# A change to a kernel

A Trainium2 kernel in Tile for eight cores. Each change is traced through the code before it is run; then its result is given, and at the end why.

## The inputs

From the reference program:

~~~python
kernel_name = 'mk_adaln_d1_jaxref_r8_7c14a1'
~~~

The reference program's inputs, by name, type and shape, before any split over the cores:

~~~text
L0_attn_x: bfloat16 [8, 512, 128]
L0_attn_A: bfloat16 [64, 64]
L0_attn_Bw: bfloat16 [64, 128]
L0_attn_Bb: bfloat16 [64]
L0_attn_Cw: bfloat16 [128, 64]
L0_attn_Cb: bfloat16 [128]
L0_attn_Dw: bfloat16 [128, 128]
L0_attn_Db: bfloat16 [128]
L0_attn_W_ih: bfloat16 [384, 128]
L0_attn_b_ih: bfloat16 [384]
L0_attn_W_hh: bfloat16 [384, 128]
L0_attn_b_hh: bfloat16 [384]
L0_attn_proj_w: bfloat16 [128, 128]
L0_attn_proj_b: bfloat16 [128]
L0_attn_gate_w: bfloat16 [2, 128]
L0_attn_gate_b: bfloat16 [2]
L0_ffn_gate_w: bfloat16 [8, 128]
L0_ffn_w1: bfloat16 [8, 128, 512]
L0_ffn_b1: bfloat16 [8, 512]
L0_ffn_w2: bfloat16 [8, 512, 128]
L0_ffn_b2: bfloat16 [8, 128]
L0_c: bfloat16 [8, 128]
L0_wmod: bfloat16 [128, 768]
~~~

## The kernel

This version passes the check below.

~~~python
from contextlib import ExitStack
from concourse import mybir
import concourse.bass as bass
from concourse.masks import make_identity
F32 = mybir.dt.float32
BF = mybir.dt.bfloat16
F16 = mybir.dt.float16
I32 = mybir.dt.int32
AF = mybir.ActivationFunctionType
ALU = mybir.AluOpType
AX = mybir.AxisListType
ET = mybir.EngineType
CORES = ("core_a", "core_b", "hbm")
T = 512
D = 128
NG = 13
WU = 64
C = 8
NJ = 32
TOL_G = 2.0 ** -5
TOL_S = 2.0 ** -4
def input_shard_spec():
    return {"L0_attn_x": (CORES, None, None), "L0_c": (CORES, None)}
def kernel(tc, ins, outs):
    nc = tc.nc
    out = outs[0]
    g = lambda n: ins["L0_attn_" + n]
    te, ve, se, gp, sy = nc.tensor, nc.vector, nc.scalar, nc.gpsimd, nc.sync
    with ExitStack() as ctx:
        cp = ctx.enter_context(tc.tile_pool(name="const", bufs=1))
        wk = ctx.enter_context(tc.tile_pool(name="work", bufs=2))
        pp = ctx.enter_context(tc.tile_pool(name="psum", bufs=1, space=bass.MemoryType.PSUM))
        def bank(tag, shape, dt=F32):
            return pp.tile(shape, dt, name=tag, tag=tag)
        def toks(i, off=0):
            lo = off + 256 * (i // 2) + i % 2
            return slice(lo, lo + 255, 2)
        def load(eng, name, shape, src):
            t = cp.tile(shape, BF, name=name)
            dst = t[:].rearrange("p (a b) d -> p a (b d)", b=2) if name == "x" else t[:]
            eng.dma_start(out=dst, in_=src)
            return t
        eps = cp.tile([128, 1], F32, name="eps")
        ve.memset(eps[:], 1e-5)
        tiny = cp.tile([128, 1], F32, name="tiny")
        se.activation(tiny[:], eps[:], AF.Ln)
        x = load(sy, "x", [128, 4, D], ins["L0_attn_x"][0].rearrange("(a p b) d -> p a b d", p=128, b=2).rearrange("p a b d -> p a (b d)"))
        wmod = load(gp, "wmod", [128, 768], ins["L0_wmod"][:, :])
        wih = load(se, "wih", [128, 3, D], g("W_ih")[:, :].rearrange("(c p) d -> p c d", p=128))
        ccol = load(sy, "ccol", [128, 1], ins["L0_c"][0].unsqueeze(1))
        whh = load(se, "whh", [128, 3, D], g("W_hh")[:, :].rearrange("(c p) d -> p c d", p=128))
        bih = load(sy, "bih", [1, 384], g("b_ih")[:].unsqueeze(0))
        bhh = load(sy, "bhh", [1, 384], g("b_hh")[:].unsqueeze(0))
        sBw = load(sy, "sBw", [64, D], g("Bw")[:, :])
        sA = load(sy, "sA", [64, 2, 64], g("A")[:, :].unsqueeze(1).to_broadcast([64, 2, 64]))
        bbr = load(sy, "bbr", [1, 2, 64], g("Bb")[:].unsqueeze(0).unsqueeze(0).to_broadcast([1, 2, 64]))
        idb = cp.tile([128, 128], BF, name="idb")
        make_identity(nc, idb[:])
        sDw = load(sy, "sDw", [128, D], g("Dw")[:, :])
        sPw = load(sy, "sPw", [128, D], g("proj_w")[:, :])
        sCw = load(sy, "sCw", [128, 2, 64], g("Cw")[:, :].unsqueeze(1).to_broadcast([128, 2, 64]))
        sgw = load(sy, "sgw", [2, D], g("gate_w")[:, :])
        cbr = load(sy, "cbr", [1, D], g("Cb")[:].unsqueeze(0))
        dbr = load(sy, "dbr", [1, D], g("Db")[:].unsqueeze(0))
        pbr = load(sy, "pbr", [1, D], g("proj_b")[:].unsqueeze(0))
        gbr = load(sy, "gbr", [1, 2], g("gate_b")[:].unsqueeze(0))
        fgw = load(sy, "fgw", [8, D], ins["L0_ffn_gate_w"][:, :])
        b1r = load(sy, "b1r", [32, D], ins["L0_ffn_b1"][:, :].rearrange("e (c p) -> (e c) p", p=128))
        b2r = load(sy, "b2r", [8, D], ins["L0_ffn_b2"][:, :])
        w2 = load(sy, "w2", [128, 32, D], ins["L0_ffn_w2"][:, :, :].rearrange("e (c p) h -> p (e c) h", p=128))
        w1 = load(sy, "w1", [128, 8, 512], ins["L0_ffn_w1"][:, :, :].rearrange("e h f -> h e f"))
        order = tc.manual_schedule(engines={ET.PE, ET.Activation, ET.DVE, ET.Pool})
        order.__enter__()
        ones = cp.tile([1, D], BF, name="ones")
        gp.memset(ones[:], 1.0)
        idh = cp.tile([128, 128], F16, name="idh")
        gp.tensor_copy(idh[:], idb[:])
        atb = cp.tile([128, 128], BF, name="atb")
        gp.memset(atb[:], 0.0)
        bxp = cp.tile([128, WU + 256], F16, name="bxp")
        gp.memset(bxp[0:64, 0:WU], 0.0)
        G = [cp.tile([128, T + 1], F16, name=f"G{i}") for i in range(2)]
        for t_ in G:
            gp.memset(t_[:, 0:1], 0.0)
        GL = G[(NG - 1) % 2]
        INJ = cp.tile([128, 4, 4, 128], F16, name="INJ")
        zer = cp.tile([128, 4, 128], F16, name="zer")
        gp.memset(zer[:], 0.0)
        hT = cp.tile([128, T], F16, name="hT")
        wihT = cp.tile([128, 3, D], BF, name="wihT")
        whhT = cp.tile([128, 3, D], BF, name="whhT")
        bwT = cp.tile([128, 64], BF, name="bwT")
        cwT = cp.tile([128, D], F16, name="cwT")
        dwT = cp.tile([128, D], F16, name="dwT")
        pwT = cp.tile([128, D], F16, name="pwT")
        gwT = cp.tile([128, 2], BF, name="gwT")
        fgT = cp.tile([128, 8], F32, name="fgT")
        b1T = cp.tile([128, 32], F32, name="b1T")
        modc = cp.tile([128, 4], F32, name="modc")
        bcol = cp.tile([128, 5], F32, name="bcol")
        gab = cp.tile([128, 2, D], F32, name="gab")
        gaB, gbB = gab[:, 0, :], gab[:, 1, :]
        gx = cp.tile([128, 4, 2], F32, name="gx")
        ybr = cp.tile([1, 2, D], F16, name="ybr")
        w2g = cp.tile([128, 32, D], BF, name="w2g")
        b2g = cp.tile([8, D], F16, name="b2g")
        S = cp.tile([128, 256], F16, name="S")
        Sw = cp.tile([128, NJ], F16, name="Sw")
        Shi = cp.tile([128, 256], BF, name="Shi")
        Slo = cp.tile([128, 256], BF, name="Slo")
        st = cp.tile([128, 4, 6], F32, name="st")
        mv = cp.tile([128, 4, 2], F32, name="mv")
        sd = cp.tile([128, 4], F32, name="sd")
        rs = cp.tile([128, 4], F32, name="rs")
        xn = cp.tile([128, 4, D], F16, name="xn")
        csb = cp.tile([128, 128], F16, name="csb")
        cc_ = cp.tile([128, 3], F32, name="cc_")
        for i in range(4):
            ve.bn_stats(st[:, i, :], x[:, i, :])
        ve.tensor_scalar(cc_[:, 0:1], ccol[:], -80.0, None, ALU.max)
        for i in range(4):
            ve.bn_aggr(mv[:, i, :], st[:, i, :])
        se.activation(cc_[:, 1:2], cc_[:, 0:1], AF.Exp, scale=-1.0)
        se.activation(sd[:], mv[:, :, 1], AF.Ln, bias=eps[:])
        se.activation(rs[:], sd[:], AF.Exp, scale=-0.5)
        ve.tensor_scalar(cc_[:, 1:2], cc_[:, 1:2], 1.0, None, ALU.add)
        ve.reciprocal(cc_[:, 2:3], cc_[:, 1:2])
        ve.tensor_scalar(csb[:], ccol[:].to_broadcast([128, 128]), cc_[:, 2:3], None, ALU.mult)
        se.activation(tiny[:], eps[:], AF.Silu)
        mcp = bank("X0", [128, 16])
        wtp = bank("ZA", [128, 3, D], BF)
        xtp = bank("ZB", [128, T], F16)
        for k in range(3):
            te.matmul(mcp[:, 4 + k:5 + k], bih[:, k * D:(k + 1) * D], ones[:, 0:1], start=True, stop=k == 2)
            if k < 2:
                te.matmul(mcp[:, 4 + k:5 + k], bhh[:, k * D:(k + 1) * D], ones[:, 0:1], start=False, stop=True)
        te.matmul(mcp[:, 7:8], bhh[:, 256:384], ones[:, 0:1], start=True, stop=True)
        for k in range(3):
            te.transpose(wtp[:, k, :], wih[:, k, :], idb[:])
        for k, j in enumerate((1, 0, 4, 3)):
            te.matmul(mcp[:, k:k + 1], wmod[:, j * D:(j + 1) * D], csb[:, 0:1], start=True, stop=True)
        te.matmul(mcp[:, 8:9], bbr[:].rearrange("o a b -> o (a b)"), ones[:, 0:1], start=True, stop=True)
        for i in range(4):
            ve.tensor_scalar(xn[:, i, :], x[:, i, :], mv[:, i, 0:1], rs[:, i:i + 1], ALU.subtract, ALU.mult)
            te.transpose(xtp[:, i * D:(i + 1) * D], xn[:, i, :], idh[:])
        se.copy(wihT[:], wtp[:])
        ve.tensor_copy(modc[:], mcp[:, 0:4])
        ve.tensor_copy(bcol[:], mcp[:, 4:9])
        ve.tensor_scalar(modc[:, 0:4:2], modc[:, 0:4:2], 1.0, None, ALU.add)
        ve.tensor_scalar(bcol[:, 3:4], bcol[:, 3:4], 0.5, None, ALU.mult)
        ile = lambda ap: ap.rearrange("d (q p) -> d p q", q=2)
        two = lambda ap: ap.rearrange("d (p q) -> d p q", q=2)
        ve.tensor_scalar(two(hT[:, 0:256]), ile(xtp[:, 0:256]), modc[:, 0:1], modc[:, 1:2], ALU.mult, ALU.add)
        se.activation(two(hT[:, 256:512]), ile(xtp[:, 256:512]), AF.Identity, bias=modc[:, 1:2], scale=modc[:, 0:1])
        ve.tensor_scalar(INJ[:, :, 0, :], zer[:], bcol[:, 3:4], None, ALU.add)
        stp = bank("s1", [128, 128], BF)
        te.transpose(stp[:, 0:64], sA[:].rearrange("m a k -> m (a k)"), idb[0:64, 0:64])
        te.transpose(stp[:, 64:128], sBw[:], idb[0:64, 0:64])
        for h in range(2):
            hs_ = slice(256 * h, 256 * h + 256)
            for k, tag in ((0, "X1"), (1, "X2"), (2, "X3")):
                ip = bank(tag, [128, 256])
                te.matmul(ip[:], wihT[:, k, :], hT[:, hs_], start=True, stop=True)
                dst = INJ[:, 2 * h:2 * h + 2, k + 1, :]
                src = ip[:].rearrange("p (s t) -> p s t", s=2)
                if k == 1:
                    ve.tensor_scalar(dst, src, bcol[:, k:k + 1], None, ALU.add)
                else:
                    se.activation(dst, src, AF.Identity, bias=bcol[:, k:k + 1])
            if h == 0:
                ve.tensor_copy(bwT[:], stp[:, 64:128])
                bp = bank("s0", [128, WU + 256])
                te.matmul(bp[0:64, 0:256], bwT[:], hT[:, 0:256], start=True, stop=True)
            else:
                te.matmul(bp[64:128, :], bwT[:], hT[:, 256 - WU:512], start=True, stop=True)
        ve.tensor_copy(atb[0:64, 0:64], stp[0:64, 0:64])
        ve.tensor_copy(atb[64:128, 64:128], stp[64:128, 0:64])
        se.activation(bxp[0:64, WU:], bp[0:64, 0:256], AF.Identity, bias=bcol[0:64, 4:5])
        ve.tensor_scalar(bxp[64:128, :], bp[64:128, :], bcol[64:128, 4:5], None, ALU.add)
        wtq = bank("ZA", [128, 3, D], BF)
        for k in range(3):
            te.transpose(wtq[:, k, :], whh[:, k, :], idb[:])
        se.copy(whhT[:, 0:2, :], wtq[:, 0:2, :])
        se.mul(whhT[:, 2, :], wtq[:, 2, :], 0.5)
        state = [None]
        step_no = [-WU]
        live = {}
        def ssm_pe():
            s = step_no[0]
            if s >= C:
                return
            p = bank(f"s{s % 2}", [128, NJ])
            i0 = WU + s
            te.matmul(p[:], idh[:], bxp[:, i0:i0 + 8 * (NJ - 1) + 1:8], start=True, stop=state[0] is None)
            if state[0] is not None:
                te.matmul(p[:], atb[:], state[0], start=False, stop=True)
            live["p"] = p
        def ssm_act():
            s = step_no[0]
            if s >= C:
                return
            step_no[0] += 1
            if s >= 0:
                o = S[:, s:s + 8 * (NJ - 1) + 1:8]
            elif s == -1:
                o = Sw[:]
            else:
                o = wk.tile([128, NJ], F16, name="ss")[:]
            se.activation(o, live["p"][:], AF.Silu)
            state[0] = o
        X = [bank(f"X{j}", [128, 2, 128]) for j in range(4)]
        Z = [bank(z_, [128, 4, 128]) for z_ in ("ZA", "ZB")]
        U = {}
        NU = 4 * NG
        def unit(u):
            if u not in U:
                k, j = u // 4, u % 4
                U[u] = {q: wk.tile([128, 128], F16, name=f"{q}{j}")[:] for q in ("tr", "tz", "z", "zc", "pm", "nn", "b")}
            return U[u]
        def zr(u, q):
            return Z[u % 2][:, 2 * ((u % 4) // 2) + q, :]
        def pe_inj(u):
            if 4 <= u < NU:
                te.matmul(X[u % 4][:], idh[:], INJ[:, u % 4, 0:2, :], start=True, stop=False, skip_group_check=True)
        def pe_w(u):
            if 4 <= u < NU:
                k, j = u // 4, u % 4
                hp = G[(k - 1) % 2][:, 128 * j:128 * j + 128]
                te.matmul(X[j][:, 1, :], whhT[:, 0, :], hp, start=False, stop=False, skip_group_check=True)
                te.matmul(X[j][:, 0, :], whhT[:, 2, :], hp, start=False, stop=True, skip_group_check=True)
                te.matmul(zr(u, 0), idh[:], INJ[:, j, 2, :], start=True, stop=False, skip_group_check=True)
                te.matmul(zr(u, 0), whhT[:, 1, :], hp, start=False, stop=True, skip_group_check=True)
        def act_rz(u):
            if u < NU:
                j, t_ = u % 4, unit(u)
                se.activation(t_["tr"], X[j][:, 1, :] if u >= 4 else INJ[:, j, 1, :], AF.Tanh, scale=0.5)
                se.activation(t_["tz"], zr(u, 0) if u >= 4 else INJ[:, j, 2, :], AF.Tanh, scale=0.5)
        def pool_z(u):
            if u < NU:
                t_ = unit(u)
                gp.tensor_scalar(t_["zc"], t_["tz"], -0.5, 0.5, ALU.mult, ALU.add)
                gp.tensor_scalar(t_["z"], t_["tz"], 0.5, 0.5, ALU.mult, ALU.add)
        def dve_pm(u):
            if u < NU:
                j, t_ = u % 4, unit(u)
                ve.scalar_tensor_tensor(t_["pm"], t_["tr"], 1.0, X[j][:, 0, :] if u >= 4 else INJ[:, j, 0, :], ALU.add, ALU.mult)
        def pe_pm(u):
            if u < NU:
                te.matmul(zr(u, 1), idh[:], INJ[:, u % 4, 3, :], start=True, stop=False, skip_group_check=True)
                te.matmul(zr(u, 1), idh[:], unit(u)["pm"], start=False, stop=True, skip_group_check=True)
        def act_n(u):
            if u < NU:
                se.activation(unit(u)["nn"], zr(u, 1), AF.Tanh)
        def dve_b(u):
            if 0 <= u:
                t_ = unit(u)
                ve.tensor_tensor(t_["b"], t_["zc"], t_["nn"], ALU.mult)
        def dve_scan(u):
            if 0 <= u:
                k, j = u // 4, u % 4
                dst, t_, lo = G[k % 2], unit(u), 128 * j
                ve.tensor_tensor_scan(dst[:, lo + 1:lo + 129], t_["z"], t_["b"], 0.0 if j == 0 else dst[:, lo:lo + 1], ALU.mult, ALU.add)
        extra = {}
        def later(n, f):
            extra.setdefault(n, []).append(f)
        mb = cp.tile([128, 256], F32, name="mb")
        ab = cp.tile([128, 256], F32, name="ab")
        tw = cp.tile([128, 426], BF, name="tw")
        nw = cp.tile([128, 192], F16, name="nw")
        idf = cp.tile([128, 128], F32, name="idf")
        w8 = cp.tile([128, 8], F32, name="w8")
        oneb = cp.tile([128, 1], BF, name="oneb")
        nid = nw[:, 64:192]
        def prep_a():
            p = bank("s0", [128, 256])
            te.matmul(p[:, 0:128], csb[:], wmod[:, 256:384], start=True, stop=True)
            te.matmul(p[:, 128:256], csb[:], wmod[:, 640:768], start=True, stop=True)
            se.copy(mb[:], p[:])
        def prep_b():
            p = bank("s1", [128, 512], BF)
            te.transpose(p[:, 0:128], sCw[:].rearrange("f a s -> f (a s)"), idb[:])
            te.transpose(p[:, 128:256], sDw[:], idb[:])
            te.transpose(p[:, 256:384], sPw[:], idb[:])
            te.transpose(p[:, 384:386], sgw[:], idb[0:2, 0:2])
            te.transpose(p[:, 386:394], fgw[:], idb[0:8, 0:8])
            te.transpose(p[:, 394:426], b1r[:], idb[0:32, 0:32])
            se.copy(tw[:], p[:, 0:426])
        def prep_c():
            p = bank("s0", [128, 4, 2])
            for i in range(4):
                te.matmul(p[:, i, :], hT[:, toks(i)], gwT[:], start=True, stop=False)
                te.matmul(p[:, i, :], ones[:], gbr[:], start=False, stop=True)
            live["gt"] = wk.tile([128, 4, 2], F32, name="gt")
            se.activation(live["gt"][:], p[:], AF.Tanh, scale=0.5)
        pool_jobs = [
            lambda: gp.tensor_scalar(ab[:], mb[:], -1.0, 0.25, ALU.mult, ALU.max),
            lambda: ve.tensor_tensor(ab[:], mb[:], ab[:], ALU.max),
            lambda: gp.tensor_scalar(mb[:], mb[:], 0.0, 2.0, ALU.is_ge, ALU.mult),
            lambda: gp.tensor_scalar(mb[:], mb[:], -1.0, None, ALU.add),
            lambda: gp.tensor_tensor(gab[:].rearrange("p a d -> p (a d)"), mb[:], ab[:], ALU.mult),
            lambda: gp.tensor_copy(gwT[:], tw[:, 384:386]),
            lambda: gp.tensor_tensor(cwT[:], tw[:, 0:128], gaB, ALU.mult),
            lambda: gp.tensor_tensor(dwT[:], tw[:, 128:256], gaB, ALU.mult),
            lambda: gp.tensor_tensor(pwT[:], tw[:, 256:384], gaB, ALU.mult),
            lambda: gp.tensor_copy(fgT[:], tw[:, 386:394]),
            lambda: gp.tensor_copy(b1T[:], tw[:, 394:426]),
            lambda: gp.tensor_tensor(cd[:], cbr[:], dbr[:], ALU.add),
            lambda: gp.tensor_tensor(ybr[:, 0, :], cd[:], gab[0:1, 0, :], ALU.mult),
            lambda: gp.tensor_tensor(ybr[:, 1, :], pbr[:], gab[0:1, 0, :], ALU.mult),
            lambda: gp.tensor_tensor(b2g[:], b2r[:], gab[0:8, 1, :], ALU.mult),
            lambda: gp.memset(nw[:], 0.0),
            lambda: gp.tensor_scalar(nid, idh[:], -1.0, None, ALU.mult),
            lambda: gp.tensor_copy(idf[:], idb[:]),
            lambda: [gp.memset(w8[:, e:e + 1], float(8 - e)) for e in range(8)],
            lambda: gp.memset(oneb[:], 1.0),
            lambda: gp.tensor_scalar(gx[:], live["gt"][:], 0.5, 0.5, ALU.mult, ALU.add),
        ]
        cd = cp.tile([1, D], F32, name="cd")
        later(5, prep_a)
        later(9, prep_b)
        for q, f in enumerate(pool_jobs):
            later(12 + q + (q > 0) + (q > 1), f)
        later(24, prep_c)
        def split_s():
            gp.tensor_copy(Shi[:], S[:])
            gp.tensor_tensor(Slo[:], S[:], Shi[:], ALU.subtract)
        okt = cp.tile([128, 3], F32, name="okt")
        okb = cp.tile([128, 3], BF, name="okb")
        junk = cp.tile([128, 256], F16, name="junk")
        def seams():
            dsp = bank("s1", [128, NJ])
            te.matmul(dsp[:], idh[:], Sw[:], start=True, stop=False, skip_group_check=True)
            te.matmul(dsp[:, 1:NJ], nid, S[:, 7:8 * (NJ - 1):8], start=False, stop=False, skip_group_check=True)
            te.matmul(dsp[:, 0:1], nw[:, 0:128], S[:, 255:256], start=False, stop=True, skip_group_check=True)
            se.activation(junk[:, 0:NJ], dsp[:], AF.Square, scale=1.0 / TOL_S, accum_out=okt[:, 2:3])
        def change(h):
            a_, b_ = G[(NG - 2) % 2], G[(NG - 1) % 2]
            p = live.setdefault("chg", None) or bank("s0", [128, T])
            live["chg"] = p
            sl = slice(1 + 256 * h, 257 + 256 * h)
            te.matmul(p[:, 256 * h:256 * h + 256], idh[:], a_[:, sl], start=True, stop=False, skip_group_check=True)
            te.matmul(p[:, 256 * h:256 * h + 256], nid, b_[:, sl], start=False, stop=True, skip_group_check=True)
        def measure():
            for h in range(2):
                se.activation(junk[:], live["chg"][:, 256 * h:256 * h + 256], AF.Square, scale=1.0 / TOL_G, accum_out=okt[:, h:h + 1])
            gp.tensor_scalar(okb[:], okt[:], 1.0, None, ALU.is_le)
        act_rz(0)
        pool_z(0)
        act_rz(1)
        pool_z(1)
        act_rz(2)
        pool_z(2)
        for n in range(-2, NU):
            dve_b(n)
            dve_pm(n + 2)
            pe_pm(n + 2)
            ssm_pe()
            if n + 3 >= 3:
                act_rz(n + 3)
                pool_z(n + 3)
            act_n(n + 2)
            ssm_act()
            dve_scan(n)
            pe_w(n + 4)
            pe_inj(n + 6)
            for f in extra.get(n, []):
                f()
            if n % 2 == 1:
                ssm_pe()
                ssm_act()
            if n == 4 * (NG - 2) + 1:
                pass
            if step_no[0] == C:
                step_no[0] += 1
                split_s()
                seams()
            if n == 4 * (NG - 1) - 1:
                change(0)
                change(1)
                measure()
        assert step_no[0] > C
        order.__exit__(None, None, None)
        tot = bank("s1", [1, 1])
        for q in range(3):
            te.matmul(tot[:], okb[:, q:q + 1], oneb[:], start=q == 0, stop=q == 2)
        flag = cp.tile([1, 1], I32, name="flag")
        se.copy(flag[:], tot[:])
        fr = nc.values_load(flag[0:1, 0:1], min_val=0, max_val=384)
        with tc.If(fr < 384):
            fb = cp
            bxf = fb.tile([64, T], F32, name="bxf")
            pb = bank("s0", [64, T])
            te.matmul(pb[:], bwT[:], hT[:], start=True, stop=True)
            ve.tensor_scalar(bxf[:], pb[:], bcol[0:64, 4:5], None, ALU.add)
            atf = fb.tile([64, 64], F32, name="atf")
            ve.tensor_copy(atf[:], atb[0:64, 0:64])
            wf = fb.tile([128, 3, D], F32, name="wf")
            ve.tensor_copy(wf[:], whhT[:])
            IC = fb.tile([128, 4, T], F16, name="IC")
            for q in range(4):
                ve.tensor_copy(IC[:, q, :].rearrange("p (s t) -> p s t", s=4), INJ[:, :, q, :])
            hs = fb.tile([64, 1], F32, name="hs")
            ve.memset(hs[:], 0.0)
            hr = fb.tile([128, 1], F32, name="hr")
            ve.memset(hr[:], 0.0)
            Sf = fb.tile([64, T], F32, name="Sf")
            with tc.For_i(0, T) as t:
                at = bass.ds(t, 1)
                cin = fb.tile([128, 4], F32, name="cin")
                ve.tensor_copy(cin[:], IC[:, :, at].rearrange("p a o -> p (a o)"))
                bx1 = fb.tile([64, 1], F32, name="bx1")
                ve.tensor_copy(bx1[:], bxf[:, at])
                pu = bank("s1", [64, 1])
                te.matmul(pu[:], atf[:], hs[:], start=True, stop=True)
                pg = bank("X0", [128, 4])
                for k in range(3):
                    te.matmul(pg[:, k:k + 1], wf[:, k, :], hr[:], start=True, stop=True)
                se.activation(hs[:], pu[:], AF.Silu, bias=bx1[:])
                ve.tensor_copy(Sf[:, at], hs[:])
                pre = fb.tile([128, 3], F32, name="pre")
                ve.tensor_tensor(pre[:, 0:1], pg[:, 0:1], cin[:, 1:2], ALU.add)
                ve.tensor_tensor(pre[:, 1:2], pg[:, 1:2], cin[:, 2:3], ALU.add)
                ve.tensor_tensor(pre[:, 2:3], pg[:, 2:3], cin[:, 0:1], ALU.add)
                tg = fb.tile([128, 2], F32, name="tg")
                se.activation(tg[:], pre[:, 0:2], AF.Tanh, scale=0.5)
                nv = fb.tile([128, 1], F32, name="nv")
                ve.scalar_tensor_tensor(nv[:], tg[:, 0:1], 1.0, pre[:, 2:3], ALU.add, ALU.mult)
                nt = fb.tile([128, 1], F32, name="nt")
                se.activation(nt[:], nv[:], AF.Tanh, bias=cin[:, 3:4])
                zz = fb.tile([128, 1], F32, name="zz")
                ve.tensor_scalar(zz[:], tg[:, 1:2], 0.5, 0.5, ALU.mult, ALU.add)
                df = fb.tile([128, 1], F32, name="df")
                ve.tensor_tensor(df[:], hr[:], nt[:], ALU.subtract)
                ve.scalar_tensor_tensor(hr[:], df[:], zz[:], nt[:], ALU.mult, ALU.add)
                ve.tensor_copy(GL[:, bass.ds(t + 1, 1)], hr[:])
            fhi = fb.tile([64, T], BF, name="fhi")
            ve.tensor_copy(fhi[:], Sf[:])
            flo = fb.tile([64, T], BF, name="flo")
            ve.tensor_tensor(flo[:], Sf[:], fhi[:], ALU.subtract)
            for o, i_ in ((Shi, fhi), (Slo, flo)):
                ve.tensor_copy(o[0:64, :], i_[:, 0:256])
                sy.dma_start(out=o[64:128, :], in_=i_[:, 256:512])
        x1 = cp.tile([128, 4, D], F32, name="x1")
        xn2 = cp.tile([128, 4, D], F32, name="xn2")
        h2f = cp.tile([128, T], F32, name="h2f")
        h2b = cp.tile([128, T], BF, name="h2b")
        selw = cp.tile([128, 4, 8], F32, name="selw")
        sel16 = cp.tile([128, 4, 8], F16, name="sel16")
        acc = cp.tile([128, 4, D], F32, name="acc")
        mine = cp.tile([128, 4, D], BF, name="mine")
        every = [cp.tile([128, 8, 256], BF, name=f"every{q}") for q in range(2)]
        se.activation(tiny[:], eps[:], AF.Ln)
        y1 = [bank("ZA", [128, 2, D]), bank("X3", [128, 2, D])]
        y2 = bank("ZB", [128, 4, D])
        for q in range(2):
            te.matmul(y1[q][:], ones[:], ybr[:, 0:1, :].to_broadcast([1, 2, D]), start=True, stop=False, skip_group_check=True)
        te.matmul(y2[:], ones[:], ybr[:, 1:2, :].to_broadcast([1, 4, D]), start=True, stop=False, skip_group_check=True)
        s2 = cp.tile([128, 4, 6], F32, name="s2")
        m2 = cp.tile([128, 4, 2], F32, name="m2")
        d2 = cp.tile([128, 4], F32, name="d2")
        r2 = cp.tile([128, 4], F32, name="r2")
        for e in range(8):
            gp.tensor_tensor(w2g[:, 4 * e:4 * e + 4, :], w2[:, 4 * e:4 * e + 4, :],
                             gbB.unsqueeze(1).to_broadcast([128, 4, D]), ALU.mult)
        for i in range(4):
            hf = i // 2
            rows = slice(64 * hf, 64 * hf + 64)
            te.matmul(y1[i // 2][:, i % 2, :], hT[:, toks(i)], dwT[:], start=False, stop=False, skip_group_check=True)
            te.matmul(y1[i // 2][:, i % 2, :], Shi[rows, i % 2:256:2], cwT[rows, :], start=False, stop=False, skip_group_check=True)
            te.matmul(y1[i // 2][:, i % 2, :], Slo[rows, i % 2:256:2], cwT[rows, :], start=False, stop=True, skip_group_check=True)
        t1s = cp.tile([128, 4, D], F32, name="t1s")
        for i in range(4):
            ve.scalar_tensor_tensor(t1s[:, i, :], y1[i // 2][:, i % 2, :], gx[:, i, 0:1], x[:, i, :], ALU.mult, ALU.add)
        for i in range(4):
            te.matmul(y2[:, i, :], GL[:, toks(i, 1)], pwT[:], start=False, stop=True, skip_group_check=True)
        h2p = [bank("X0", [128, 256]), bank("X1", [128, 256])]
        for hf in range(2):
            for i in (2 * hf, 2 * hf + 1):
                ve.scalar_tensor_tensor(x1[:, i, :], y2[:, i, :], gx[:, i, 1:2], t1s[:, i, :], ALU.mult, ALU.add)
                ve.bn_stats(s2[:, i, :], x1[:, i, :])
                ve.bn_aggr(m2[:, i, :], s2[:, i, :])
            hh = slice(2 * hf, 2 * hf + 2)
            se.activation(d2[:, hh], m2[:, hh, 1], AF.Ln, bias=eps[:])
            se.activation(r2[:, hh], d2[:, hh], AF.Exp, scale=-0.5)
            for q, i in enumerate((2 * hf, 2 * hf + 1)):
                ve.tensor_scalar(xn2[:, i, :], x1[:, i, :], m2[:, i, 0:1], r2[:, i:i + 1], ALU.subtract, ALU.mult)
                te.transpose(h2p[hf][:, q * D:(q + 1) * D], xn2[:, i, :], idf[:])
            sl = slice(hf * 256, hf * 256 + 256)
            se.activation(h2b[:, sl], h2p[hf][:], AF.Identity, bias=modc[:, 3:4], scale=modc[:, 2:3])
            ve.tensor_scalar(h2f[:, sl], h2p[hf][:], modc[:, 2:3], modc[:, 3:4], ALU.mult, ALU.add)
        def gating(hf):
            hh = slice(2 * hf, 2 * hf + 2)
            t8 = lambda nm: cp.tile([128, 2, 8], F32, name=f"{nm}{hf}")
            t1_ = lambda nm: cp.tile([128, 2], F32, name=f"{nm}{hf}")
            bc = lambda v: v[:].unsqueeze(2).to_broadcast([128, 2, 8])
            lp = bank("X3", [128, 2, 8])
            for q in range(2):
                i = 2 * hf + q
                te.matmul(lp[:, q, :], h2f[:, i * D:(i + 1) * D], fgT[:], start=True, stop=True)
            mx, sm, ew, em = (t1_(q) for q in ("mx", "sm", "ew", "em"))
            dl, ex, eq, oh = (t8(q) for q in ("dl", "ex", "eq", "oh"))
            ve.tensor_reduce(mx[:], lp[:], AX.X, ALU.max)
            ve.tensor_tensor(dl[:], lp[:], bc(mx), ALU.subtract)
            se.activation(ex[:], dl[:], AF.Exp)
            ve.scalar_tensor_tensor(eq[:], dl[:], 0.0, w8[:].unsqueeze(1).to_broadcast([128, 2, 8]), ALU.is_ge, ALU.mult)
            ve.tensor_reduce(em[:], eq[:], AX.X, ALU.max)
            ve.tensor_tensor(oh[:], eq[:], bc(em), ALU.is_equal)
            ve.tensor_reduce(sm[:], ex[:], AX.X, ALU.add)
            ve.reciprocal(ew[:], sm[:])
            ve.tensor_tensor(selw[:, hh, :], oh[:], bc(ew), ALU.mult)
            gp.tensor_copy(sel16[:, hh, :], selw[:, hh, :])
            swp = bank("X3", [8, 256], F16)
            for q in range(2):
                te.transpose(swp[:, q * D:(q + 1) * D], sel16[:, 2 * hf + q, :], idh[:])
            swT = cp.tile([8, 256], F16, name=f"swT{hf}")
            ve.tensor_copy(swT[:], swp[:])
            b2p = bank("X3", [128, 2, D])
            for q in range(2):
                te.matmul(b2p[:, q, :], swT[:, q * D:(q + 1) * D], b2g[:], start=True, stop=True)
            ve.tensor_tensor(acc[:, hh, :], b2p[:], x1[:, hh, :], ALU.add)
        nev = [0]
        def expert(hf, e):
            sl = slice(hf * 256, hf * 256 + 256)
            hid = wk.tile([128, 4, 256], BF, name="hid", bufs=3)
            for c in range(4):
                u = bank(("X0", "X1", "X2", "s0", "s1")[nev[0] % 5], [128, 256])
                te.matmul(u[:], w1[:, e, c * D:(c + 1) * D], h2b[:, sl], start=True, stop=True)
                col = b1T[:, 4 * e + c:4 * e + c + 1]
                if nev[0] % 3 == 2:
                    ve.tensor_scalar(hid[:, c, :], u[:], col, 0.0, ALU.add, ALU.max)
                else:
                    se.activation(hid[:, c, :], u[:], AF.Relu, bias=col)
                nev[0] += 1
            o = bank(("ZA", "ZB")[e % 2], [128, 2, D])
            for q in range(2):
                i = 2 * hf + q
                for c in range(4):
                    te.matmul(o[:, q, :], hid[:, c, q * D:(q + 1) * D], w2g[:, 4 * e + c, :], start=c == 0, stop=c == 3)
                dst = mine if e == 7 else acc
                ve.scalar_tensor_tensor(dst[:, i, :], o[:, q, :], selw[:, i, e:e + 1], acc[:, i, :], ALU.mult, ALU.add)
        for hf in range(2):
            gating(hf)
            for e in range(8):
                expert(hf, e)
            with tc.collective(replica_groups=[list(range(8))], shared_outs=[every[hf][:]], sems=1) as cc:
                (recv,) = cc.sems
                cc.remote_dma_broadcast_einops(every[hf][:], mine[:, 2 * hf:2 * hf + 2, :].rearrange("p n d -> p (n d)"),
                                               remote_sem=recv, repeat="R p f -> S p R f")
                cc.wait_inc(recv, 16, acquire=[every[hf][:]])
            sy.dma_start(out=out[:, hf * 256:hf * 256 + 256, :].rearrange("r (p n) d -> p r (n d)", p=128),
                         in_=every[hf][:])
~~~

## The check

Each version is built for the chip and then run in the instruction-level simulator with its race detector on. The run must end, and the outputs must be finite and agree with the reference within bounds. A version can fail by a data race, a semaphore race, a deadlock, NaN or inf, wrong values, a read of memory that it has not written, or a refusal by the build. The simulator fills memory that was never written with NaN and refuses most reads of bytes that still belong to an earlier tile. Tile gives a tile its slot at its first write; tiles of one tag take their slots in the order in which the code first writes them, while other ready work may be reordered; a deadlock over slots is found when the kernel is built. The race detector takes semaphore waits and drains, with what follows from them, as order. Queue order serves between TensorE's matmuls and transposes, except in the row-tile case below; on another engine it does not order a compute instruction's write after an earlier compute instruction's read, whatever the distance. It also counts as data races, when nothing orders them, two engines on one PSUM bank and 32-partition quadrant, reads included; two matmuls from different row tiles of one tiling mode into one bank and quadrant; and two Pool instructions in which different Q7 cores both read or both write the same 16 partitions, the cores being counted from each operand's start partition. A wait on an engine's compute instruction covers its earlier compute instructions. Most reads of SBUF or PSUM bytes last written under another tensor's name are refused, padding included.

## Change 1, to the kernel above

~~~diff
--- before.py
+++ after.py
@@ -228,12 +228,19 @@
                 hp = G[(k - 1) % 2][:, 128 * j:128 * j + 128]
                 te.matmul(X[j][:, 1, :], whhT[:, 0, :], hp, start=False, stop=False, skip_group_check=True)
                 te.matmul(X[j][:, 0, :], whhT[:, 2, :], hp, start=False, stop=True, skip_group_check=True)
+        def pe_wz(u):
+            if 4 <= u < NU:
+                k, j = u // 4, u % 4
+                hp = G[(k - 1) % 2][:, 128 * j:128 * j + 128]
                 te.matmul(zr(u, 0), idh[:], INJ[:, j, 2, :], start=True, stop=False, skip_group_check=True)
                 te.matmul(zr(u, 0), whhT[:, 1, :], hp, start=False, stop=True, skip_group_check=True)
-        def act_rz(u):
+        def act_r(u):
             if u < NU:
                 j, t_ = u % 4, unit(u)
                 se.activation(t_["tr"], X[j][:, 1, :] if u >= 4 else INJ[:, j, 1, :], AF.Tanh, scale=0.5)
+        def act_z(u):
+            if u < NU:
+                j, t_ = u % 4, unit(u)
                 se.activation(t_["tz"], zr(u, 0) if u >= 4 else INJ[:, j, 2, :], AF.Tanh, scale=0.5)
         def pool_z(u):
             if u < NU:
@@ -343,34 +350,35 @@
         def measure():
             for h in range(2):
                 se.activation(junk[:], live["chg"][:, 256 * h:256 * h + 256], AF.Square, scale=1.0 / TOL_G, accum_out=okt[:, h:h + 1])
-            gp.tensor_scalar(okb[:], okt[:], 1.0, None, ALU.is_le)
-        act_rz(0)
-        pool_z(0)
-        act_rz(1)
-        pool_z(1)
-        act_rz(2)
-        pool_z(2)
+        for u in range(3):
+            act_r(u)
+            act_z(u)
+            pool_z(u)
         for n in range(-2, NU):
             dve_b(n)
             dve_pm(n + 2)
             pe_pm(n + 2)
+            if n >= 0:
+                act_r(n + 3)
+            if "second" in live:
+                live.pop("second")
+                ssm_act()
             ssm_pe()
-            if n + 3 >= 3:
-                act_rz(n + 3)
+            if n >= 0:
+                act_z(n + 3)
                 pool_z(n + 3)
             act_n(n + 2)
             ssm_act()
             dve_scan(n)
             pe_w(n + 4)
+            if n % 3 == 1 or n < 4:
+                ssm_pe()
+                live["second"] = True
+            pe_wz(n + 4)
             pe_inj(n + 6)
             for f in extra.get(n, []):
                 f()
-            if n % 2 == 1:
-                ssm_pe()
-                ssm_act()
-            if n == 4 * (NG - 2) + 1:
-                pass
-            if step_no[0] == C:
+            if step_no[0] == C and "second" not in live:
                 step_no[0] += 1
                 split_s()
                 seams()
@@ -379,6 +387,10 @@
                 change(1)
                 measure()
         assert step_no[0] > C
+        gp.tensor_scalar(okb[:], okt[:], 1.0, None, ALU.is_le)
+        for e in range(8):
+            gp.tensor_tensor(w2g[:, 4 * e:4 * e + 4, :], w2[:, 4 * e:4 * e + 4, :],
+                             gbB.unsqueeze(1).to_broadcast([128, 4, D]), ALU.mult)
         order.__exit__(None, None, None)
         tot = bank("s1", [1, 1])
         for q in range(3):
@@ -459,9 +471,6 @@
         m2 = cp.tile([128, 4, 2], F32, name="m2")
         d2 = cp.tile([128, 4], F32, name="d2")
         r2 = cp.tile([128, 4], F32, name="r2")
-        for e in range(8):
-            gp.tensor_tensor(w2g[:, 4 * e:4 * e + 4, :], w2[:, 4 * e:4 * e + 4, :],
-                             gbB.unsqueeze(1).to_broadcast([128, 4, D]), ALU.mult)
         for i in range(4):
             hf = i // 2
             rows = slice(64 * hf, 64 * hf + 64)
~~~

### Trace

1. The diff, in its order.
 - `pe_w` is split: X matmuls stay, Z matmuls move to `pe_wz` (banks ZA/ZB, tile `Z[u % 2]`).
 - `act_rz` is split into `act_r` (reads X bank, writes `tr`) and `act_z` (reads Z bank, writes `tz`).
 - `measure` loses the `okb` compare, and the three prologue pairs of calls become a loop.
 - Main loop: `act_r(n + 3)` moves before `ssm_pe()`; a second recurrence step starts after `pe_w` and its `ssm_act()` runs in the next trip. Tags s0, s1; key `live["second"]`.
 - The odd-trip pair of SSM calls is removed; the seam condition gains `"second" not in live`.
 - `okb` and eight `w2g` multiplies on Pool go to the end of the scheduled region; the old `w2g` loop goes.

2. Step count. The recurrence runs s = -64..7, 72 steps. The loop has 54 trips (n = -2..51), each with one main step. Second steps start when `n % 3 == 1 or n < 4`: n = -2..3 gives 6. Main-step tallies at trip end: n=-2 gives -63 with one pending; n=-1 gives -61; n=0 -59; n=1 -57; n=2 -55; n=3 -53; n=4 -51 (pending again, 4 % 3 = 1); n=5 -49 with nothing pending. From there three trips give four steps: n=8 -45, n=11 -41, and n = 5+3k gives -49+4k. At k=14, n=47, the value is 7; the main step at n=48 does s=7 and makes it 8 = C. So `step_no[0] == C` holds at n=48.

3. Is something pending at n=48 that suppresses the seams? n=46 sets it (46 % 3 = 1), n=47 pops it, 47 % 3 = 2 and 48 % 3 = 0 set nothing. So `split_s()` and `seams()` run once at n=48 and `step_no` becomes 9. At n=49 the flag is set again, but `ssm_pe` returns on `s >= C`; at n=50 it is popped and `ssm_act` returns before touching `step_no`. The closing `assert step_no[0] > C` sees 9.

4. Could the pending second step deadlock over a slot? Tags s0 and s1 have one slot each (`bufs=1`). A step whose matmuls have been written but whose `ssm_act` comes only next trip holds its slot; a prep or change tile of that tag, written in between, would wait for an ACT read that the fixed order puts behind that tile's own ACT read. So it is enough that each foreign use falls on a trip that leaves nothing pending. `prep_a` (s0) at n=5: 5 % 3 = 2. `prep_b` (s1) at n=9: remainder 0. `prep_c` (s0) at n=24: remainder 0. `change` (s0) at n=47: remainder 2. `seams` (s1) at n=48: remainder 0. All five are clear, and none is below n=4. This suspicion closes on `if n % 3 == 1 or n < 4:`.

5. Banks within the recurrence. At trip n=4: the pending s=-53 is read by `ssm_act` first, then `ssm_pe` for s=-52 takes the other tag, its act follows, then `ssm_pe` for s=-51 takes the first tag, whose reader has already been issued. `live["p"]` is never overwritten before its act: every `ssm_pe` is followed by exactly one `ssm_act` before the next `ssm_pe`. `state[0]` is therefore always the output of the immediately preceding step. The `ss` tiles (two slots): the tile of step s is read by the matmul of s+1, which is written before the act of s+2 reuses the slot.

6. Bank use at n=47 and 48 in detail. At n=47 the popped step is s=5 (s1) and the main step s=6 (s0); `change` takes s0 after the act of s=6, and `measure` reads it in the same trip. At n=48, s=7 uses s1, its act reads it, then `dsp` takes s1. The later `tot` on s1 follows the `Square` of `seams`. No wait points forward.

7. Does `okb` see all three columns? `okt[:, 0:2]` is written at n=47 and `okt[:, 2:3]` now at n=48, after `measure`. Had the compare stayed in `measure` it would have read column 2 unwritten. The added line after the assert comes after both, and before the `tot` matmuls that read `okb`. `junk` is written by both on ACT, and nothing reads it. `change` compares G[1] (k=11, complete through `dve_scan(47)`) with G[0] (k=10), since `change` stays behind the scan of unit 47; its meaning is unaltered.

8. Do `seams` and `split_s` have their other inputs? `nw` is zeroed by job q=15 at n = 12+15+2 = 29, `nid` at 30, `oneb` at 33; n=48 is later. `Sw` is written at s=-1, and S columns by s=0..7, the last at n=48 before the call. All 256 columns of S (8 offsets by 32) are filled.

9. The split gates. `act_r(n+3)` reads X[(n+3)%4], whose `pe_w(n+3)` was issued in trip n-1. `act_z(n+3)` reads `zr(n+3, 0)`, written by `pe_wz(n+3)` in trip n-1. First trips: n=0 handles u=3, which reads INJ; u=0..2 come from the prologue loop; n=1 handles u=4, with `pe_w(4)`/`pe_wz(4)` at n=0 after `dve_scan(0)`. Middle, n=20: `act_r(23)` follows `pe_w(23)` of n=19, whose `hp` is the scan of unit 19. Last: n=48 handles u=51 and n=49 gives 52, which returns on `u < NU`. `pool_z` still comes after `act_z`, and `dve_pm(n+2)` still uses a `tr` from the trip before.

10. PSUM accumulate bits. The Trainium skill's PSUM page states that a `first_mm` matmul clears the bits of the whole bank over the written quadrants. Could moving `pe_wz` break an open group? In a Z bank each group is a start matmul plus one accumulating matmul, written adjacently in both `pe_wz` and `pe_pm`; the SSM step now lies between `pe_w` and `pe_wz`, not inside a pair. In X[j], `pe_inj` opens and `pe_w` two trips later accumulates; other starts go to other banks. Data of finished groups in the same Z bank survives, since only bits are cleared.

11. Two engines on one bank: `pe_wz(n+4)` writes Z[n % 2] while `act_n(n+2)` reads that bank. The read is issued earlier, and Tile serializes same-bank pairs of different engines in a tensor. `pe_inj(n+6)` overwrites X[(n+2)%4] after `act_r(n+2)` (previous trip) and `dve_pm(n+2)` (this trip). Each dependency points backwards in program order.

12. The moved `w2g` multiplies on Pool: SBUF operands only, as GpSimd requires. `w2` is loaded at the top by a Sync DMA, an engine outside the manual schedule. `gab` comes from the job at n=18. `w2g` is first read by `expert`, well below. The `If` body touches neither `w2g` nor `gab`. All operands start at partition 0, so each Pool core keeps its own partitions.

13. Weighing. No fault was met. The riskiest new access is the matmul pair left pending across a trip in a single-slot bank; it closes because trips 5, 9, 24, 47 and 48 leave nothing pending, and the seam test also demands `"second" not in live`. The forecast is that the version passes.

Verdict before the run: it passes the check (chance of passing: 95 in 100).

### Result

The version passed the check.

## Why change 1 passed

A near version read memory that it had not written, or went out of bounds:

~~~text
concourse.bass_interp.WorkerFailure: Worker process crashed during simulation: 1 (exit code 1), 2 (exit code 1), 3 (exit code 1), 4 (exit code 1), 5 (exit code 1), 6 (exit code 1), 7 (exit code 1), 8 (exit code 1)
Worker 1 raised RuntimeError: Attempt to read data for sbuf tensor okt_301 (id: 76) accessed memory that's partially uninitialized
(The other workers' errors are in this exception's `raised`, and on stderr.)
~~~

From that version to this one:

~~~diff
--- before.py
+++ after.py
@@ -351,5 +351,4 @@
             for h in range(2):
                 se.activation(junk[:], live["chg"][:, 256 * h:256 * h + 256], AF.Square, scale=1.0 / TOL_G, accum_out=okt[:, h:h + 1])
-            gp.tensor_scalar(okb[:], okt[:], 1.0, None, ALU.is_le)
         for u in range(3):
             act_r(u)
@@ -389,4 +388,5 @@
                 measure()
         assert step_no[0] > C
+        gp.tensor_scalar(okb[:], okt[:], 1.0, None, ALU.is_le)
         for e in range(8):
             gp.tensor_tensor(w2g[:, 4 * e:4 * e + 4, :], w2[:, 4 * e:4 * e + 4, :],
~~~

The easiest place to break was `okt`, whose three columns come from two places. `measure` writes columns 0 and 1 through `accum_out=okt[:, h:h + 1]` at n = 47. `seams` writes column 2 through `accum_out=okt[:, 2:3]`, and under the new pacing of the recurrence it runs only at n = 48, where `step_no[0]` reaches C.

In the near version the compare `gp.tensor_scalar(okb[:], okt[:], 1.0, None, ALU.is_le)` still stood inside `measure`, so at n = 47 it read all of `okt[:]` with column 2 unwritten. The message bears this out, without naming the column: a read of `okt_301` that is "partially uninitialized". The one difference here is that the compare stands after `assert step_no[0] > C`, behind both writers in the code, and the Tile dependency makes it wait for them.

In the kernel before the change the compare could stay in `measure`, because two steps per odd trip finished the recurrence at n = 45 and `seams` ran before n = 47. The rule, that every byte a read like this compare takes must have been written earlier in the code, comes from the check and the message.

The other risk, a second step left pending in a one-slot bank, closes because trips 5, 9, 24, 47 and 48 leave nothing pending.

On a chip. No chip run of this version is shown, and a pass in the simulator leaves that open.

The trace in hindsight. Step 7 decided it: it named the moved compare and the read of column 2 that a compare left in `measure` would make, which the near version's message confirms. Steps 2 to 4 supply the counts, and a recount agrees: six second steps by n = 3, -49 at n = 5, 7 at n = 47, 8 at n = 48. Step 8's job times (29, 30, 33) also recount. The pass settles the doubts about the pending slots, when the kernel is built, and about the order of `seams` after `change` and `measure`, in the simulator only.

To carry over. When a change re-paces one of two interleaved chains, recount the trip at which each writer of a shared tile runs, and check that a read of the whole tile stands after the last of them.
